# Retimed tail of the second sweep: per-block step lags, a doubled root buffer with its semaphores, and a later place for the h products in sweep one

A Trainium2 kernel in raw Bass, reviewed for correctness before it was run.

## The reference

~~~python
import numpy as np
import jax
import jax.numpy as jnp
def _softmax(x, axis=-1):
    return jax.nn.softmax(x, axis=axis)
def _gelu(x):
    return jax.nn.gelu(x, approximate=True)
def _silu(x):
    return jax.nn.silu(x)
def _sigmoid(x):
    return jax.nn.sigmoid(x)
def _layernorm(x, axis=-1, eps=1e-05):
    m = jnp.mean(x, axis=axis, keepdims=True)
    v = jnp.var(x, axis=axis, keepdims=True)
    return (x - m) / jnp.sqrt(v + eps)
def _scatter_add(tgt, idx, src, axis=0):
    return tgt.at[idx].add(src)
def _segment_sum(src, seg, n):
    return jax.ops.segment_sum(src, seg, n)
kernel_name = 'mk_adj_resnorm_d2_adj_r2_2e016f'
def setup_inputs(seed: int=0):
    np.random.seed(seed)
    _w = jnp.asarray
    def _rec_inputs():
        import jax
        import jax.numpy as jnp
        _gk = jax.random.key(seed)
        x = -0.0005207 + 1.001 * jax.random.normal(jax.random.fold_in(_gk, 1), (4096, 128), jnp.float32)
        _w = (1.0 + jnp.arange(4096, dtype=jnp.float32)) ** (-0.5)
        _w = _w / _w.mean()
        _pij = jnp.clip(0.00195312 * _w[:, None] * _w[None, :], 0.0, 1.0)
        _a = jax.random.uniform(jax.random.fold_in(_gk, 2), (4096, 4096)) < _pij
        _a = jnp.logical_or(_a, jnp.eye(4096, dtype=bool))
        _af = _a.astype(jnp.float32)
        _af = _af * jax.random.uniform(jax.random.fold_in(_gk, 3), (4096, 4096), jnp.float32, 0.05, 1)
        adj = _af
        return (x, adj)
    x, adj = _rec_inputs()
    def _L0_gnn_setup():
        import jax, jax.numpy as jnp
        import numpy as np
        N = 4096
        D = 128
        L = 3
        def _cxin_conv(x, a, eps, W, b):
            ax = a @ x
            h = ax + (1.0 + eps[0]) * ax
            for i in range(L):
                h = jax.nn.relu(h @ W[i].T + b[i])
            return h
        key = jax.random.key(seed)
        ks = jax.random.split(key, 8)
        s = 1.0 / np.sqrt(D)
        return {'x1': jax.random.normal(ks[0], (N, D), jnp.float32), 'x2': jax.random.normal(ks[1], (N, D), jnp.float32), 'G1': jax.random.uniform(ks[2], (N, N), jnp.float32), 'G2': jax.random.uniform(ks[3], (N, N), jnp.float32), 'eps1': jnp.zeros((1,), jnp.float32), 'eps2': jnp.zeros((1,), jnp.float32), 'W1': jax.random.normal(ks[4], (L, D, D), jnp.float32) * s, 'b1': jnp.zeros((L, D), jnp.float32), 'W2': jax.random.normal(ks[5], (L, D, D), jnp.float32) * s, 'b2': jnp.zeros((L, D), jnp.float32), 'Wm': jax.random.normal(ks[6], (D, 2 * D), jnp.float32) * (1.0 / np.sqrt(2 * D)), 'bm': jnp.zeros((D,), jnp.float32)}
    _L0_gnn_all = _L0_gnn_setup()
    _L0_gnn_in = {k: v for k, v in _L0_gnn_all.items() if k in ('x2', 'eps1', 'eps2', 'W1', 'b1', 'W2', 'b2', 'Wm', 'bm')}
    del _L0_gnn_all
    def _L1_gnn_setup():
        import jax, jax.numpy as jnp
        import numpy as np
        N = 4096
        F_IN = 128
        F_OUT = 128
        key = jax.random.key(seed)
        k1, k2, k3 = jax.random.split(key, 3)
        H = jax.random.normal(k1, (N, F_IN), dtype=jnp.float32)
        A_tilde = jax.random.uniform(k2, (N, N), dtype=jnp.float32)
        limit = np.sqrt(6.0 / (F_IN + F_OUT)).astype(np.float32)
        W = jax.random.uniform(k3, (F_IN, F_OUT), dtype=jnp.float32, minval=-limit, maxval=limit)
        return {'H': H, 'A_tilde': A_tilde, 'W': W}
    _L1_gnn_all = _L1_gnn_setup()
    _L1_gnn_in = {k: v for k, v in _L1_gnn_all.items() if k in ('W',)}
    del _L1_gnn_all
    return {'x': x, 'adj': adj, 'L0_gnn_x2': _L0_gnn_in['x2'], 'L0_gnn_eps1': _L0_gnn_in['eps1'], 'L0_gnn_eps2': _L0_gnn_in['eps2'], 'L0_gnn_W1': _L0_gnn_in['W1'], 'L0_gnn_b1': _L0_gnn_in['b1'], 'L0_gnn_W2': _L0_gnn_in['W2'], 'L0_gnn_b2': _L0_gnn_in['b2'], 'L0_gnn_Wm': _L0_gnn_in['Wm'], 'L0_gnn_bm': _L0_gnn_in['bm'], 'L1_gnn_W': _L1_gnn_in['W']}
def reference(x, adj, L0_gnn_x2, L0_gnn_eps1, L0_gnn_eps2, L0_gnn_W1, L0_gnn_b1, L0_gnn_W2, L0_gnn_b2, L0_gnn_Wm, L0_gnn_bm, L1_gnn_W):
    import jax
    import jax.numpy as jnp
    def _L0_gnn_ref(x1, x2, G1, G2, eps1, eps2, W1, b1, W2, b2, Wm, bm):
        import jax, jax.numpy as jnp
        import numpy as np
        N = 4096
        D = 128
        L = 3
        def _cxin_conv(x, a, eps, W, b):
            ax = a @ x
            h = ax + (1.0 + eps[0]) * ax
            for i in range(L):
                h = jax.nn.relu(h @ W[i].T + b[i])
            return h
        out1 = _cxin_conv(x1, G1, eps1, W1, b1)
        out2 = _cxin_conv(x2, G2, eps2, W2, b2)
        merged = jnp.concatenate((out1, out2), axis=1)
        return merged @ Wm.T + bm
    def _L1_gnn_ref(H, A_tilde, W):
        import jax, jax.numpy as jnp
        import numpy as np
        N = 4096
        F_IN = 128
        F_OUT = 128
        d_inv_sqrt = jnp.sum(A_tilde, axis=1) ** (-0.5)
        A_norm = d_inv_sqrt[:, None] * A_tilde * d_inv_sqrt[None, :]
        H_next = A_norm @ H @ W
        return jax.nn.relu(H_next)
    x = _layernorm(x + _L0_gnn_ref(x, L0_gnn_x2, adj, adj, L0_gnn_eps1, L0_gnn_eps2, L0_gnn_W1, L0_gnn_b1, L0_gnn_W2, L0_gnn_b2, L0_gnn_Wm, L0_gnn_bm), axis=-1)
    x = _layernorm(x + _L1_gnn_ref(x, adj, L1_gnn_W), axis=-1)
    return x
_drawn_inputs = setup_inputs
def setup_inputs(seed=0):
    import zlib
    import numpy as np
    out = dict(_drawn_inputs(seed))
    spreads = {'L0_gnn_b1': (0.0, 0.1), 'L0_gnn_b2': (0.0, 0.1), 'L0_gnn_bm': (0.0, 0.1)}
    factors = {}
    for name, (base, spread) in spreads.items():
        noise = np.random.default_rng([zlib.crc32(name.encode()), seed]).standard_normal(out[name].shape)
        drawn = base * np.exp(spread * noise) if base else spread * noise
        out[name] = jnp.asarray(drawn.astype(out[name].dtype))
    for name, factor in factors.items():
        out[name] = (out[name] * factor).astype(out[name].dtype)
    return out
~~~

## The kernel before

This version passed the check below.

~~~python
import concourse.bass as bass
from concourse import mybir
F32 = mybir.dt.float32
F32R = mybir.dt.float32r
ALU = mybir.AluOpType
ACT = mybir.ActivationFunctionType
P = 128
N = 4096
D = 128
BLOCK = 512
NB = N // BLOCK
JT = BLOCK // P
UT = 2
UNIT = UT * BLOCK
UPC = JT // UT
UPB = NB * UPC
LAYERS = 3
LN_EPS = 1e-5
EARLY = 2
ORDER = list(range(NB - 1, NB - 1 - EARLY, -1)) + list(range(NB - EARLY))
POS = {b: k for k, b in enumerate(ORDER)}
HB = NB - EARLY
RAW_SLOTS = 8
SPLIT_SLOTS = 4
SWEEP2 = [(i, [b for b in range(min(i, HB), NB)]) for i in range(NB)]
UNITS2 = [(i, b, u) for i, blocks in SWEEP2 for b in blocks for u in range(UPC)]
N1 = NB * UPB
FIRST = [min(m for m, x in enumerate(UNITS2) if x[0] == i) for i in range(NB)]
LAST = [max(m for m, x in enumerate(UNITS2) if x[0] == i) for i in range(NB)]
AGG_LAG, OUT_LAG, RELU_LAG, ADD_LAG, STATS_LAG, MOMENTS_LAG = 4, 4, 8, 10, 11, 12
SQRT_LAG, ROOT_LAG, RSTD_LAG, NORM_LAG = 14, 15, 16, 18
STEPS2 = len(UNITS2) + NORM_LAG + 1
PAIRS = NB // 2
SPLIT2 = [(pair, br) for pair in (3, 0, 1) for br in range(2)] + \
    [(None, s) for s in range(SPLIT_SLOTS)] + [(2, br) for br in range(2)]
SPLIT2_SLOTS = len(SPLIT2)
FREED_BY = [max(POS[2 * pair], POS[2 * pair + 1]) * UPC + UPC - 1 if pair is not None
            else UPB - SPLIT_SLOTS + s for pair, s in SPLIT2]
PRE = 6
PRE_AFTER = {FREED_BY[m] + SPLIT_SLOTS: [q for q in range(PRE) if FREED_BY[q] == FREED_BY[m]]
             for m in range(PRE)}
N7 = (NB - 1) * UPB
TAIL = []
for u in range(UPB):
    TAIL += [("turn", u)] + [("sweep2", m) for m in PRE_AFTER.get(u, [])]
TAIL += [("sweep2", m) for m in range(PRE, len(UNITS2))]
AT_TURN = {u: N7 + k for k, (kind, u) in enumerate(TAIL) if kind == "turn"}
AT_SWEEP2 = {m: N7 + k for k, (kind, m) in enumerate(TAIL) if kind == "sweep2"}
W_LAYER = [[(3 * br + l) * D for l in range(LAYERS)] for br in range(2)]
W_MERGE = [6 * D, 7 * D]
W_GCN = 8 * D
B_LAYER = [[3 * br + l for l in range(LAYERS)] for br in range(2)]
TURNS = (NB - 2) // 2
HID_STEPS = 2 * (LAYERS + 1)
MLP_STEPS = 2 * LAYERS
def build(nc, adj, x1, x2, weights, biases, eps, bm, out):
    from contextlib import ExitStack
    with ExitStack() as ctx:
        def sb(name, shape, dt=F32):
            return ctx.enter_context(nc.sbuf_tensor(name, shape, dt))
        def bank(name):
            return ctx.enter_context(nc.psum_tensor(name, [P, BLOCK], F32))
        def sem(name):
            return ctx.enter_context(nc.semaphore(name))
        x_hi = [sb(f"x{br}_hi", [P, NB * BLOCK], F32R) for br in range(2)]
        x_lo = [sb(f"x{br}_lo", [P, NB * BLOCK], F32R) for br in range(2)]
        hs_hi = sb("hs_hi", [P, NB * BLOCK], F32R)
        hs_lo = sb("hs_lo", [P, NB * BLOCK], F32R)
        res = sb("res", [P, NB * BLOCK])
        part = sb("part", [P, NB * BLOCK])
        raw = sb("raw", [P, RAW_SLOTS * UNIT])
        a_hi = sb("a_hi", [P, SPLIT_SLOTS * UNIT], F32R)
        a_lo = sb("a_lo", [P, SPLIT_SLOTS * UNIT], F32R)
        rowacc = sb("rowacc", [P, UNIT])
        rowsum = sb("rowsum", [P, BLOCK])
        hid = [sb(f"hid{br}", [P, BLOCK]) for br in range(2)]
        wts = sb("wts", [P, 9 * D])
        bias = sb("bias", [P, 6])
        gain = sb("gain", [P, 2])
        bm_all = sb("bm_all", [P, D])
        ones = sb("ones", [P, 1])
        dinv = sb("dinv", [P, NB * JT])
        stats = [sb(f"stats{q}", [P, JT * 6]) for q in range(2)]
        meanvar = [sb(f"meanvar{q}", [P, JT * 2]) for q in range(2)]
        rstd = [sb(f"rstd{q}", [P, JT]) for q in range(2)]
        shift = [sb(f"shift{q}", [P, JT]) for q in range(2)]
        root = sb("root", [P, 3 * JT])
        dcur = sb("dcur", [P, JT])
        sum_bank = [[bank(f"sum{par}{br}") for br in range(2)] for par in range(2)]
        ah_bank = bank("ah")
        mlp_bank = [bank(f"mlp{br}") for br in range(2)]
        mix_bank = bank("mix")
        ah2_bank = [sum_bank[0][0], ah_bank]
        z_bank = [sum_bank[0][1], sum_bank[1][1]]
        s_x = [sem(f"x_loaded{k}") for k in range(NB)]
        s_xh = sem("x_hi_ready")
        s_xp = sem("x_parts_ready")
        s_res = sem("x_plus_bm")
        s_w = sem("weights_loaded")
        s_ones = sem("ones_ready")
        s_gain = sem("gain_ready")
        s_raw = [sem(f"raw_loaded{s}") for s in range(RAW_SLOTS)]
        s_hi = sem("a_hi_ready")
        s_lo = sem("a_lo_ready")
        s_used = sem("split_slots_free")
        s_acc = sem("rowacc_step")
        s_hid = sem("hidden_ready")
        s_mlp = sem("layer_done")
        s_deg = sem("degree_done")
        s_dinv = sem("dinv_ready")
        s_mix = sem("mix_done")
        s_ln = sem("ln_step")
        s_h = sem("h_ready")
        s_part = sem("part_saved")
        s_agg = sem("agg_ready")
        s_z = sem("z_done")
        s_relu = sem("relu_ready")
        s_ln2 = [sem(f"ln2_step{q}") for q in range(2)]
        s_root = sem("root_step")
        s_tick = sem("vector_tick")
        s_shift = sem("shift_ready")
        s_sqrt = sem("sqrt_done")
        s_fin = sem("result_ready")
        s_out = sem("last_stored")
        s_out_pool = sem("others_stored")
        block = ctx.enter_context(nc.Block())
        LN_STEPS = 6
        LN2_STEPS = 4
        ROOT_STEPS = 4
        def slot(n):
            return raw[:, (n % RAW_SLOTS) * UNIT:(n % RAW_SLOTS + 1) * UNIT]
        def split(s):
            return a_hi, a_lo, slice((s % SPLIT_SLOTS) * UNIT, (s % SPLIT_SLOTS + 1) * UNIT)
        def split2(m):
            pair, s = SPLIT2[m % SPLIT2_SLOTS]
            if pair is None:
                return split(s)
            return x_hi[s], x_lo[s], slice(pair * UNIT, (pair + 1) * UNIT)
        def free2(m):
            if m < SPLIT2_SLOTS:
                return SPLIT_SLOTS + N7 + FREED_BY[m] + 1
            return SPLIT_SLOTS + N1 + m - SPLIT2_SLOTS + 1
        def loads(n):
            return 16 * (n // RAW_SLOTS + 1)
        def cols(t, b, n=1):
            return t[:, b * BLOCK:(b + n) * BLOCK]
        def stage(k):
            return cols(part, k)
        @block.sync
        def _(sp):
            def load_x(k):
                sp.dma_start(cols(res, ORDER[k]), x1[ORDER[k]]).then_inc(s_x[k], 16)
                sp.dma_start(stage(k), x2[ORDER[k]]).then_inc(s_x[k], 16)
            load_x(0)
            for n in range(UPB):
                if n >= RAW_SLOTS:
                    sp.wait_ge(s_lo, n - RAW_SLOTS + 1)
                sp.dma_start(slot(n), adj[n]).then_inc(s_raw[n % RAW_SLOTS], 16)
                if n == 0:
                    load_x(1)
                if n == 4:
                    sp.dma_start(wts[:, :], weights).then_inc(s_w, 16)
                if n % UPC == UPC - 1 and n // UPC + 2 < NB:
                    load_x(n // UPC + 2)
            with sp.Fori(UPB // RAW_SLOTS, N7 // RAW_SLOTS) as turn:
                for s in range(RAW_SLOTS):
                    n = turn * RAW_SLOTS + s
                    sp.wait_ge(s_lo, turn * RAW_SLOTS + (s - RAW_SLOTS + 1))
                    sp.dma_start(slot(s), adj[bass.ds(n, 1)].rearrange("a p f -> p (a f)"))\
                      .then_inc(s_raw[s], 16)
            for n, (kind, k) in enumerate(TAIL, N7):
                if kind == "turn":
                    source = N7 + k
                else:
                    i, b, u = UNITS2[k]
                    source = i * UPB + POS[b] * UPC + u
                sp.wait_ge(s_lo, n - RAW_SLOTS + 1)
                sp.dma_start(slot(n), adj[source]).then_inc(s_raw[n % RAW_SLOTS], 16)
            sp.wait_ge(s_fin, NB)
            sp.dma_start(out[NB - 1], cols(res, NB - 1)).then_inc(s_out, 16)
            sp.wait_ge(s_out, 16)
        @block.gpsimd
        def _(pool):
            pool.memset(ones[:, :], 1.0).then_inc(s_ones, 1)
            pool.wait_ge(s_w, 64)
            pool.wait_ge(s_xp, 2 * NB)
            for b in range(NB):
                r = cols(res, b).rearrange("p (t d) -> p t d", d=D)
                pool.tensor_tensor(r, r, bm_all[:, None, :].to_broadcast([P, JT, D]),
                                   ALU.add).then_inc(s_res, 1)
            for i in range(NB - 1):
                pool.wait_ge(s_fin, i + 1)
                pool.dma_start(out[i], cols(res, i)).then_inc(s_out_pool, 16)
            pool.wait_ge(s_out_pool, 16 * (NB - 1))
        @block.scalar
        def _(act):
            act.dma_start(bias[:, :], biases).then_inc(s_w, 16)
            act.dma_start(bm_all[:, :], bm.to_broadcast([P, D])).then_inc(s_w, 16)
            act.dma_start(gain[:, :], eps.to_broadcast([P, 2])).then_inc(s_w, 16)
            def high(s, loaded, free, to):
                hi, _, c = to
                act.wait_ge(s_raw[s % RAW_SLOTS], loaded)
                act.wait_ge(s_used, free)
                nc.scalar.activation(hi[:, c], slot(s), ACT.Copy).then_inc(s_hi, 1)
            def high2(m):
                high(AT_SWEEP2[m], loads(AT_SWEEP2[m]), free2(m), split2(m))
            def sums_out(m, par):
                act.wait_ge(s_used, (m + 1) * UPB + SPLIT_SLOTS)
                for br in range(2):
                    nc.scalar.activation(hid[br][:, :], sum_bank[par][br][:, :], ACT.Identity,
                                         scale=gain[:, br:br + 1]).then_inc(s_hid, 1)
            def relus(m, l):
                for br in range(2):
                    act.wait_ge(s_mlp, m * MLP_STEPS + (2 * l + br + 1))
                    c = B_LAYER[br][l]
                    nc.scalar.activation(hid[br][:, :], mlp_bank[br][:, :], ACT.Relu,
                                         bias=bias[:, c:c + 1]).then_inc(s_hid, 1)
            def save_part(m):
                nc.scalar.activation(part[:, bass.ds(m * BLOCK, BLOCK)], ah_bank[:, :],
                                     ACT.Copy).then_inc(s_part, 1)
            def x_high(q):
                k, br = q // 2, q % 2
                act.wait_ge(s_x[k], 32)
                nc.scalar.activation(cols(x_hi[br], ORDER[k]), cols(res, ORDER[k]) if br == 0 else stage(k),
                                     ACT.Copy).then_inc(s_xh, 1)
            def block_turn(g, par, has_part=lambda step: step(), last=False):
                for u in range(UPB):
                    if last:
                        high(AT_TURN[u], loads(AT_TURN[u]), g * UPB + u + 1, split(u))
                        for m in PRE_AFTER.get(u, []):
                            high2(m)
                    else:
                        high(u, g * loads(UPB - 1) + loads(u), g * UPB + (u + 1), split(u))
                    if isinstance(g, int) and g == 0 and u + 2 < 2 * NB:
                        x_high(u + 2)
                    if isinstance(g, int) and g == 0:
                        continue
                    if u == 2:
                        sums_out(g - 1, 1 - par)
                    if u == 3:
                        relus(g - 1, 0)
                        square_root((g - 1) * 2)
                    if u == 4:
                        relus(g - 1, 1)
                        relus(g - 1, 2)
                        has_part(lambda: save_part(g - 1))
                    if u == 6:
                        square_root((g - 1) * 2 + 1)
            def square_root(call):
                act.wait_ge(s_root, call * ROOT_STEPS + 1)
                nc.scalar.activation(root[:, JT:2 * JT], root[:, 0:JT], ACT.Sqrt).then_inc(s_sqrt, 1)
            def not_first(step):
                with act.If(turn > 0):
                    step()
            act.sem_inc(s_part, 1)
            x_high(0)
            x_high(1)
            block_turn(0, 0)
            act.wait_ge(s_gain, 1)
            with act.Fori(0, TURNS) as turn:
                block_turn(turn * 2 + 1, 1, not_first)
                block_turn(turn * 2 + 2, 0)
            block_turn(NB - 1, 1, last=True)
            for m in range(PRE, STEPS2):
                if m < len(UNITS2):
                    high2(m)
                if m == PRE + 2:
                    sums_out(NB - 1, 1)
                    save_part(NB - 1)
                if m == PRE + 3:
                    relus(NB - 1, 0)
                    square_root((NB - 1) * 2)
                if m == PRE + 4:
                    relus(NB - 1, 1)
                    relus(NB - 1, 2)
                if m == PRE + 8:
                    square_root((NB - 1) * 2 + 1)
                for i in range(NB):
                    if LAST[i] + RELU_LAG == m:
                        act.wait_ge(s_z, i + 1)
                        if i >= 2:
                            act.wait_ge(s_ln2[i % 2], LN2_STEPS * (i // 2 - 1) + 1)
                        for t in range(JT):
                            o = (i % 2) * BLOCK + t * P
                            c = i * JT + t
                            ins = nc.scalar.activation(rowacc[:, o:o + D], z_bank[i % 2][:, t * D:(t + 1) * D],
                                                       ACT.Relu, scale=dinv[:, c:c + 1])
                        ins.then_inc(s_relu, 1)
                    if LAST[i] + SQRT_LAG == m:
                        square_root(2 * NB + i)
                    if LAST[i] + NORM_LAG == m:
                        act.wait_ge(s_shift, i + 1)
                        for t in range(JT):
                            r = res[:, i * BLOCK + t * D:i * BLOCK + (t + 1) * D]
                            ins = nc.scalar.activation(r, r, ACT.Identity, bias=shift[i % 2][:, t:t + 1],
                                                       scale=rstd[i % 2][:, t:t + 1])
                        ins.then_inc(s_fin, 1)
        @block.vector
        def _(dve):
            def x_low(q):
                k, br = q // 2, q % 2
                dve.wait_ge(s_xh, q + 1)
                nc.vector.tensor_tensor(cols(x_lo[br], ORDER[k]), cols(res, ORDER[k]) if br == 0 else stage(k),
                                        cols(x_hi[br], ORDER[k]).bitcast(F32), ALU.subtract).then_inc(s_xp, 1)
            def low(n, s, to):
                hi, lo, c = to
                dve.wait_ge(s_hi, n + 1)
                nc.vector.tensor_tensor(lo[:, c], slot(s), hi[:, c].bitcast(F32),
                                        ALU.subtract).then_inc(s_lo, 1)
            def low2(m):
                n = AT_SWEEP2[m]
                dve.wait_ge(s_raw[n % RAW_SLOTS], loads(n))
                low(n, n, split2(m))
            value, sroot, fix = root[:, 0:JT], root[:, JT:2 * JT], root[:, 2 * JT:3 * JT]
            def invert(call, r):
                base = call * ROOT_STEPS + 1
                dve.wait_ge(s_sqrt, call + 1)
                nc.vector.reciprocal(r, sroot).then_inc(s_root, 1)
                dve.wait_ge(s_root, base + 1)
                nc.vector.tensor_tensor(fix, r, r, ALU.mult).then_inc(s_root, 1)
            def newton(call, r, done):
                base = call * ROOT_STEPS + 1
                dve.wait_ge(s_root, base + 2)
                nc.vector.scalar_tensor_tensor(out=fix, in0=fix, scalar=-0.5, in1=value,
                                               op0=ALU.mult, op1=ALU.mult).then_inc(s_root, 1)
                dve.wait_ge(s_root, base + 3)
                nc.vector.scalar_tensor_tensor(out=r, in0=fix, scalar=1.5, in1=r,
                                               op0=ALU.add, op1=ALU.mult).then_inc(done, 1)
            def degree_value(m):
                dve.wait_ge(s_deg, m + 1)
                nc.vector.tensor_copy(value, mix_bank[:, 0:JT]).then_inc(s_root, 1)
            def degree(m):
                invert(m * 2, dcur[:, :])
                newton(m * 2, dcur[:, :], s_dinv)
                dve.wait_ge(s_dinv, 2 * m + 1)
                nc.vector.tensor_copy(dinv[:, bass.ds(m * JT, JT)], dcur[:, :]).then_inc(s_dinv, 1)
            def statistics(r, s, base, q=0):
                dve.wait_ge(s, base + 1)
                dve.sem_inc(s_tick)
                for t in range(JT):
                    ins = nc.vector.bn_stats(stats[q][:, 6 * t:6 * t + 6], r(t))
                ins.then_inc(s, 1)
            def moments(s, base, q=0):
                dve.wait_ge(s, base + 2)
                dve.sem_inc(s_tick)
                for t in range(JT):
                    ins = nc.vector.bn_aggr(meanvar[q][:, 2 * t:2 * t + 2], stats[q][:, 6 * t:6 * t + 6])
                ins.then_inc(s, 1)
                dve.wait_ge(s, base + 3)
                nc.vector.tensor_scalar(value, meanvar[q][:, 1:2 * JT:2], LN_EPS, None, ALU.add)\
                  .then_inc(s_root, 1)
            def h_rows(m):
                return lambda t: res[:, bass.ds(m * BLOCK + t * D, D)]
            def h_add(m):
                dve.wait_ge(s_mix, m + 1)
                dve.wait_ge(s_res, NB)
                r = res[:, bass.ds(m * BLOCK, BLOCK)]
                nc.vector.tensor_tensor(r, mix_bank[:, :], r, ALU.add).then_inc(s_ln, 1)
            def h_normalise(m):
                r = h_rows(m)
                dve.wait_ge(s_ln, m * LN_STEPS + 4)
                for t in range(JT):
                    ins = nc.vector.tensor_scalar(r(t), r(t), meanvar[0][:, 2 * t:2 * t + 1],
                                                  rstd[0][:, t:t + 1], ALU.subtract, ALU.mult)
                ins.then_inc(s_ln, 1)
            def h_high(m):
                r = h_rows(m)
                dve.wait_ge(s_ln, m * LN_STEPS + 5)
                for t in range(JT):
                    ins = nc.vector.tensor_scalar(hs_hi[:, bass.ds(m * BLOCK + t * D, D)], r(t),
                                                  dcur[:, t:t + 1], None, ALU.mult)
                ins.then_inc(s_ln, 1)
            def h_low(m):
                r = h_rows(m)
                dve.wait_ge(s_ln, m * LN_STEPS + 6)
                for t in range(JT):
                    c = bass.ds(m * BLOCK + t * D, D)
                    ins = nc.vector.scalar_tensor_tensor(
                        out=hs_lo[:, c], in0=r(t), scalar=dcur[:, t:t + 1], in1=hs_hi[:, c].bitcast(F32),
                        op0=ALU.mult, op1=ALU.subtract)
                ins.then_inc(s_h, 1)
            def make_h(m):
                base = m * LN_STEPS
                h_add(m)
                statistics(h_rows(m), s_ln, base)
                moments(s_ln, base)
                invert(m * 2 + 1, rstd[0][:, :])
                newton(m * 2 + 1, rstd[0][:, :], s_ln)
                h_normalise(m)
                h_high(m)
                h_low(m)
            ACC_STEPS = UPB + 1
            def block_turn(g, last=False):
                for u in range(UPB):
                    n = AT_TURN[u] if last else g * UPB + u
                    s = n if last else u
                    dve.wait_ge(s_raw[s % RAW_SLOTS], loads(s) if last else g * loads(UPB - 1) + loads(u))
                    if u == 0:
                        if not isinstance(g, int) or g > 0:
                            dve.wait_ge(s_acc, g * ACC_STEPS)
                        nc.vector.tensor_copy(rowacc[:, :], slot(s)).then_inc(s_acc, 1)
                    else:
                        dve.wait_ge(s_acc, g * ACC_STEPS + u)
                        nc.vector.tensor_tensor(rowacc[:, :], rowacc[:, :], slot(s), ALU.add)\
                          .then_inc(s_acc, 1)
                    if u == UPB - 1:
                        dve.wait_ge(s_acc, g * ACC_STEPS + UPB)
                        nc.vector.tensor_tensor(rowsum[:, :], rowacc[:, 0:BLOCK], rowacc[:, BLOCK:UNIT],
                                                ALU.add).then_inc(s_acc, 1)
                    low(n, s, split(u))
                    if last:
                        for m in PRE_AFTER.get(u, []):
                            low2(m)
                    if isinstance(g, int) and g == 0:
                        if u + 2 < 2 * NB:
                            x_low(u + 2)
                        continue
                    if u == 3:
                        degree_value(g - 1)
                    if u == 4:
                        degree(g - 1)
                    if u == 5:
                        make_h(g - 1)
            x_low(0)
            x_low(1)
            block_turn(0)
            dve.wait_ge(s_w, 64)
            nc.vector.tensor_scalar(gain[:, :], gain[:, :], 1.0, 1.0, ALU.add, ALU.add).then_inc(s_gain, 1)
            with dve.Fori(0, TURNS) as turn:
                block_turn(turn * 2 + 1)
                block_turn(turn * 2 + 2)
            block_turn(NB - 1, last=True)
            def aggregate(i):
                dve.wait_ge(s_used, SPLIT_SLOTS + N1 + LAST[i] + 1)
                if i >= 2:
                    dve.wait_ge(s_z, i - 1)
                if i == 0:
                    nc.vector.tensor_copy(hid[0][:, :], ah2_bank[0][:, :]).then_inc(s_agg, 1)
                else:
                    dve.wait_ge(s_part, i + 1)
                    nc.vector.tensor_tensor(hid[i % 2][:, :], ah2_bank[i % 2][:, :], cols(part, i),
                                            ALU.add).then_inc(s_agg, 1)
            def result(i):
                return lambda t: res[:, i * BLOCK + t * D:i * BLOCK + (t + 1) * D]
            h = NB - 1
            for m in range(PRE, STEPS2):
                if m < len(UNITS2):
                    low2(m)
                if m == PRE + 3:
                    degree_value(NB - 1)
                if m == PRE + 4:
                    degree(NB - 1)
                if m == PRE + 5:
                    h_add(h)
                if m == PRE + 6:
                    statistics(h_rows(h), s_ln, h * LN_STEPS)
                if m == PRE + 7:
                    moments(s_ln, h * LN_STEPS)
                if m == PRE + 8:
                    invert(h * 2 + 1, rstd[0][:, :])
                if m == PRE + 9:
                    newton(h * 2 + 1, rstd[0][:, :], s_ln)
                if m == PRE + 10:
                    h_normalise(h)
                if m == PRE + 11:
                    h_high(h)
                if m == PRE + 12:
                    h_low(h)
                for i in range(NB):
                    q, base = i % 2, LN2_STEPS * (i // 2)
                    lag = m - LAST[i]
                    if lag == AGG_LAG:
                        aggregate(i)
                    if lag == ADD_LAG:
                        dve.wait_ge(s_relu, i + 1)
                        o = (i % 2) * BLOCK
                        nc.vector.tensor_tensor(cols(res, i), rowacc[:, o:o + BLOCK], cols(res, i), ALU.add)\
                          .then_inc(s_ln2[q], 1)
                    if lag == STATS_LAG:
                        statistics(result(i), s_ln2[q], base, q)
                    if lag == MOMENTS_LAG:
                        moments(s_ln2[q], base, q)
                    if lag == ROOT_LAG:
                        if i >= 2:
                            dve.wait_ge(s_fin, i - 1)
                        invert(2 * NB + i, rstd[q][:, :])
                    if lag == RSTD_LAG:
                        newton(2 * NB + i, rstd[q][:, :], s_ln2[q])
                        dve.wait_ge(s_ln2[q], base + 4)
                        nc.vector.scalar_tensor_tensor(out=shift[q][:, :], in0=meanvar[q][:, 0:2 * JT:2], scalar=-1.0,
                                                       in1=rstd[q][:, :], op0=ALU.mult, op1=ALU.mult)\
                          .then_inc(s_shift, 1)
        @block.tensor
        def _(pe):
            pe.sem_inc(s_used, SPLIT_SLOTS)
            def product(acc, w_hi, w_lo, j, at, half, first, last, open_end=False):
                hi, lo, c = at
                wc = slice(j * P, (j + 1) * P)
                ac = slice(c.start + half * BLOCK, c.start + (half + 1) * BLOCK)
                nc.tensor.matmul(acc[:, :], w_hi[:, wc], hi[:, ac], start=first, stop=False,
                                 skip_group_check=open_end)
                nc.tensor.matmul(acc[:, :], w_hi[:, wc], lo[:, ac], start=False, stop=False,
                                 skip_group_check=open_end)
                return nc.tensor.matmul(acc[:, :], w_lo[:, wc], hi[:, ac], start=False, stop=last,
                                        skip_group_check=open_end)
            def degree(m):
                for t in range(JT):
                    mm = nc.tensor.matmul(mix_bank[:, t:t + 1], rowsum[:, t * P:(t + 1) * P], ones[:, :],
                                          start=True, stop=True)
                mm.then_inc(s_deg, 1)
            def layer(m, l):
                for br in range(2):
                    pe.wait_ge(s_hid, m * HID_STEPS + (2 * l + br + 1))
                    c = W_LAYER[br][l]
                    nc.tensor.matmul(mlp_bank[br][:, :], wts[:, c:c + D], hid[br][:, :],
                                     start=True, stop=True).then_inc(s_mlp, 1)
            def merge(m):
                pe.wait_ge(s_hid, (m + 1) * HID_STEPS)
                pe.wait_ge(s_dinv, 2 * m + 2)
                for t in range(JT):
                    for br in range(2):
                        mm = nc.tensor.matmul(mix_bank[:, t * D:(t + 1) * D], hid[br][:, t * P:(t + 1) * P],
                                              wts[:, W_MERGE[br]:W_MERGE[br] + D],
                                              start=(br == 0), stop=(br == 1))
                mm.then_inc(s_mix, 1)
            MLP_AT = {0: lambda m: degree(m), 1: lambda m: layer(m, 0), 2: lambda m: layer(m, 1),
                      3: lambda m: layer(m, 2), 4: lambda m: merge(m)}
            def block_turn(g, par, h_ready, last=False):
                for u in range(UPB):
                    k, b = u // UPC, ORDER[u // UPC]
                    j0 = b * JT + (u % UPC) * UT
                    if u % UPC == 0:
                        pe.wait_ge(s_xp, 2 * k + 2)
                    pe.wait_ge(s_lo, AT_TURN[u] + 1 if last else g * UPB + (u + 1))
                    def products_h():
                        pe.wait_ge(s_h, b + 1)
                        if b == 0 and u % UPC == 0:
                            pe.wait_ge(s_part, g)
                        for half in range(UT):
                            product(ah_bank, hs_hi, hs_lo, j0 + half, split(u), half,
                                    b == 0 and u % UPC == 0 and half == 0,
                                    u % UPC == UPC - 1 and half == UT - 1, open_end=True)
                    if b < HB:
                        h_ready(b, products_h)
                    for half in range(UT):
                        for br in range(2):
                            mm = product(sum_bank[par][br], x_hi[br], x_lo[br], j0 + half, split(u), half,
                                         u == 0 and half == 0, u == UPB - 1 and half == UT - 1)
                        if half == UT - 1:
                            mm.then_inc(s_used, 1)
                        if u * UT + half in MLP_AT and not (isinstance(g, int) and g == 0):
                            MLP_AT[u * UT + half](g - 1)
            def in_turn(first):
                def h_ready(b, step):
                    least = (b - first) // 2
                    if least < 0:
                        step()
                    else:
                        with pe.If(turn > least):
                            step()
                return h_ready
            block_turn(0, 0, lambda b, step: None)
            pe.wait_ge(s_ones, 1)
            pe.wait_ge(s_w, 64)
            with pe.Fori(0, TURNS) as turn:
                block_turn(turn * 2 + 1, 1, in_turn(1))
                block_turn(turn * 2 + 2, 0, in_turn(2))
            block_turn(NB - 1, 1, lambda b, step: step(), last=True)
            def out_product(i):
                pe.wait_ge(s_agg, i + 1)
                if i >= 2:
                    pe.wait_ge(s_relu, i - 1)
                for t in range(JT):
                    mm = nc.tensor.matmul(z_bank[i % 2][:, t * D:(t + 1) * D], hid[i % 2][:, t * P:(t + 1) * P],
                                          wts[:, W_GCN:W_GCN + D], start=True, stop=True)
                mm.then_inc(s_z, 1)
            for m, (i, b, u) in enumerate(UNITS2):
                j0 = b * JT + u * UT
                if m == FIRST[i]:
                    if i == 1:
                        pe.wait_ge(s_part, NB)
                    if i >= 2:
                        pe.wait_ge(s_agg, i - 1)
                pe.wait_ge(s_h, b + 1)
                pe.wait_ge(s_lo, AT_SWEEP2[m] + 1)
                for half in range(UT):
                    mm = product(ah2_bank[i % 2], hs_hi, hs_lo, j0 + half, split2(m), half,
                                 m == FIRST[i] and half == 0, m == LAST[i] and half == UT - 1)
                    if half == UT - 1:
                        mm.then_inc(s_used, 1)
                    if m * UT + half in MLP_AT:
                        MLP_AT[m * UT + half](NB - 1)
                for q in range(NB):
                    if LAST[q] + OUT_LAG == m:
                        out_product(q)
            for q in range(NB):
                if LAST[q] + OUT_LAG >= len(UNITS2):
                    out_product(q)
def kernel(x, adj, L0_gnn_x2, L0_gnn_eps1, L0_gnn_eps2, L0_gnn_W1, L0_gnn_b1, L0_gnn_W2, L0_gnn_b2,
           L0_gnn_Wm, L0_gnn_bm, L1_gnn_W):
    import numpy as np
    import concourse.bacc as bacc
    from concourse.bass_utils import run_bass_kernel_spmd
    def c(a):
        return np.ascontiguousarray(np.asarray(a))
    def by_tile(a):
        return c(np.asarray(a).reshape(NB, JT, P, D).transpose(0, 2, 1, 3).reshape(NB, P, BLOCK))
    a = np.asarray(adj).reshape(NB, BLOCK, NB, UPC, UT, P)[:, :, ORDER]
    units = c(a.transpose(0, 2, 3, 5, 4, 1).reshape(N1, P, UNIT))
    w1, w2, wm = np.asarray(L0_gnn_W1), np.asarray(L0_gnn_W2), np.asarray(L0_gnn_Wm)
    weights = c(np.concatenate([*(w.T for w in w1), *(w.T for w in w2), wm[:, :D].T, wm[:, D:].T,
                                np.asarray(L1_gnn_W)], axis=1))
    arrays = {
        "adj": units, "x1": by_tile(x), "x2": by_tile(L0_gnn_x2), "weights": weights,
        "biases": c(np.concatenate([np.asarray(L0_gnn_b1).T, np.asarray(L0_gnn_b2).T], axis=1)),
        "eps": c(np.concatenate([np.asarray(L0_gnn_eps1), np.asarray(L0_gnn_eps2)])[None, :]),
        "bm": c(np.asarray(L0_gnn_bm)[None, :]),
    }
    nc = bacc.Bacc("TRN2", target_bir_lowering=False, num_devices=1)
    args = [nc.dram_tensor(name, a.shape, F32, kind="ExternalInput").ap() for name, a in arrays.items()]
    args.append(nc.dram_tensor("out", (NB, P, BLOCK), F32, kind="ExternalOutput").ap())
    build(nc, *args)
    r = run_bass_kernel_spmd(nc, [arrays], core_ids=[0])
    out = r.results[0]["out"]
    return np.ascontiguousarray(out.reshape(NB, P, JT, D).transpose(0, 2, 1, 3).reshape(N, D))
~~~

## The change

The end of the kernel is a serial chain of aggregate, output product, relu, layer norm and store for the last row blocks, and the change shortens it. Each block gets its own lags through `LAGS` and `STEP_AT`, with tighter ones for the last three blocks. So that neighbouring blocks can overlap their square-root work, `root`, `s_root` and `s_sqrt` become pairs indexed by block parity, and `end_root` numbers the calls. In sweep one the h products move behind three of the unit's four sum products, so TensorE has work to do before it waits for `s_h`.

~~~diff
--- before.py
+++ after.py
@@ -26,11 +26,15 @@
 UNITS2 = [(i, b, u) for i, blocks in SWEEP2 for b in blocks for u in range(UPC)]
 N1 = NB * UPB
 FIRST = [min(m for m, x in enumerate(UNITS2) if x[0] == i) for i in range(NB)]
 LAST = [max(m for m, x in enumerate(UNITS2) if x[0] == i) for i in range(NB)]
-AGG_LAG, OUT_LAG, RELU_LAG, ADD_LAG, STATS_LAG, MOMENTS_LAG = 4, 4, 8, 10, 11, 12
-SQRT_LAG, ROOT_LAG, RSTD_LAG, NORM_LAG = 14, 15, 16, 18
-STEPS2 = len(UNITS2) + NORM_LAG + 1
+STEP_NAMES = ("aggregate", "out", "relu", "add", "stats", "moments", "sqrt", "root", "rstd", "norm")
+LAGS = {i: (4, 4, 8, 10, 11, 12, 14, 15, 16, 18) for i in range(NB)}
+LAGS[NB - 3] = (4, 4, 8, 9, 10, 11, 12, 13, 14, 15)
+LAGS[NB - 2] = (4, 4, 6, 7, 8, 9, 10, 11, 12, 13)
+LAGS[NB - 1] = (1, 1, 4, 5, 6, 7, 8, 9, 10, 11)
+STEP_AT = {i: {name: LAST[i] + lag for name, lag in zip(STEP_NAMES, LAGS[i])} for i in range(NB)}
+STEPS2 = max(at["norm"] for at in STEP_AT.values()) + 1
 PAIRS = NB // 2
 SPLIT2 = [(pair, br) for pair in (3, 0, 1) for br in range(2)] + \
     [(None, s) for s in range(SPLIT_SLOTS)] + [(2, br) for br in range(2)]
 SPLIT2_SLOTS = len(SPLIT2)
@@ -83,9 +87,9 @@
         stats = [sb(f"stats{q}", [P, JT * 6]) for q in range(2)]
         meanvar = [sb(f"meanvar{q}", [P, JT * 2]) for q in range(2)]
         rstd = [sb(f"rstd{q}", [P, JT]) for q in range(2)]
         shift = [sb(f"shift{q}", [P, JT]) for q in range(2)]
-        root = sb("root", [P, 3 * JT])
+        root = [sb(f"root{q}", [P, 3 * JT]) for q in range(2)]
         dcur = sb("dcur", [P, JT])
         sum_bank = [[bank(f"sum{par}{br}") for br in range(2)] for par in range(2)]
         ah_bank = bank("ah")
         mlp_bank = [bank(f"mlp{br}") for br in range(2)]
@@ -115,19 +119,21 @@
         s_agg = sem("agg_ready")
         s_z = sem("z_done")
         s_relu = sem("relu_ready")
         s_ln2 = [sem(f"ln2_step{q}") for q in range(2)]
-        s_root = sem("root_step")
+        s_root = [sem(f"root_step{q}") for q in range(2)]
         s_tick = sem("vector_tick")
         s_shift = sem("shift_ready")
-        s_sqrt = sem("sqrt_done")
+        s_sqrt = [sem(f"sqrt_done{q}") for q in range(2)]
         s_fin = sem("result_ready")
         s_out = sem("last_stored")
         s_out_pool = sem("others_stored")
         block = ctx.enter_context(nc.Block())
         LN_STEPS = 6
         LN2_STEPS = 4
         ROOT_STEPS = 4
+        def end_root(i):
+            return (2 * NB, 0)[i % 2] + i // 2, i % 2
         def slot(n):
             return raw[:, (n % RAW_SLOTS) * UNIT:(n % RAW_SLOTS + 1) * UNIT]
         def split(s):
             return a_hi, a_lo, slice((s % SPLIT_SLOTS) * UNIT, (s % SPLIT_SLOTS + 1) * UNIT)
@@ -245,11 +251,11 @@
                         relus(g - 1, 2)
                         has_part(lambda: save_part(g - 1))
                     if u == 6:
                         square_root((g - 1) * 2 + 1)
-            def square_root(call):
-                act.wait_ge(s_root, call * ROOT_STEPS + 1)
-                nc.scalar.activation(root[:, JT:2 * JT], root[:, 0:JT], ACT.Sqrt).then_inc(s_sqrt, 1)
+            def square_root(call, q=0):
+                act.wait_ge(s_root[q], call * ROOT_STEPS + 1)
+                nc.scalar.activation(root[q][:, JT:2 * JT], root[q][:, 0:JT], ACT.Sqrt).then_inc(s_sqrt[q], 1)
             def not_first(step):
                 with act.If(turn > 0):
                     step()
             act.sem_inc(s_part, 1)
@@ -275,9 +281,10 @@
                     relus(NB - 1, 2)
                 if m == PRE + 8:
                     square_root((NB - 1) * 2 + 1)
                 for i in range(NB):
-                    if LAST[i] + RELU_LAG == m:
+                    at = STEP_AT[i]
+                    if at["relu"] == m:
                         act.wait_ge(s_z, i + 1)
                         if i >= 2:
                             act.wait_ge(s_ln2[i % 2], LN2_STEPS * (i // 2 - 1) + 1)
                         for t in range(JT):
@@ -285,11 +292,11 @@
                             c = i * JT + t
                             ins = nc.scalar.activation(rowacc[:, o:o + D], z_bank[i % 2][:, t * D:(t + 1) * D],
                                                        ACT.Relu, scale=dinv[:, c:c + 1])
                         ins.then_inc(s_relu, 1)
-                    if LAST[i] + SQRT_LAG == m:
-                        square_root(2 * NB + i)
-                    if LAST[i] + NORM_LAG == m:
+                    if at["sqrt"] == m:
+                        square_root(*end_root(i))
+                    if at["norm"] == m:
                         act.wait_ge(s_shift, i + 1)
                         for t in range(JT):
                             r = res[:, i * BLOCK + t * D:i * BLOCK + (t + 1) * D]
                             ins = nc.scalar.activation(r, r, ACT.Identity, bias=shift[i % 2][:, t:t + 1],
@@ -310,29 +317,31 @@
             def low2(m):
                 n = AT_SWEEP2[m]
                 dve.wait_ge(s_raw[n % RAW_SLOTS], loads(n))
                 low(n, n, split2(m))
-            value, sroot, fix = root[:, 0:JT], root[:, JT:2 * JT], root[:, 2 * JT:3 * JT]
-            def invert(call, r):
+            value = [root[q][:, 0:JT] for q in range(2)]
+            sroot = [root[q][:, JT:2 * JT] for q in range(2)]
+            fix = [root[q][:, 2 * JT:3 * JT] for q in range(2)]
+            def invert(r, call, q=0):
                 base = call * ROOT_STEPS + 1
-                dve.wait_ge(s_sqrt, call + 1)
-                nc.vector.reciprocal(r, sroot).then_inc(s_root, 1)
-                dve.wait_ge(s_root, base + 1)
-                nc.vector.tensor_tensor(fix, r, r, ALU.mult).then_inc(s_root, 1)
-            def newton(call, r, done):
+                dve.wait_ge(s_sqrt[q], call + 1)
+                nc.vector.reciprocal(r, sroot[q]).then_inc(s_root[q], 1)
+                dve.wait_ge(s_root[q], base + 1)
+                nc.vector.tensor_tensor(fix[q], r, r, ALU.mult).then_inc(s_root[q], 1)
+            def newton(r, done, call, q=0):
                 base = call * ROOT_STEPS + 1
-                dve.wait_ge(s_root, base + 2)
-                nc.vector.scalar_tensor_tensor(out=fix, in0=fix, scalar=-0.5, in1=value,
-                                               op0=ALU.mult, op1=ALU.mult).then_inc(s_root, 1)
-                dve.wait_ge(s_root, base + 3)
-                nc.vector.scalar_tensor_tensor(out=r, in0=fix, scalar=1.5, in1=r,
+                dve.wait_ge(s_root[q], base + 2)
+                nc.vector.scalar_tensor_tensor(out=fix[q], in0=fix[q], scalar=-0.5, in1=value[q],
+                                               op0=ALU.mult, op1=ALU.mult).then_inc(s_root[q], 1)
+                dve.wait_ge(s_root[q], base + 3)
+                nc.vector.scalar_tensor_tensor(out=r, in0=fix[q], scalar=1.5, in1=r,
                                                op0=ALU.add, op1=ALU.mult).then_inc(done, 1)
             def degree_value(m):
                 dve.wait_ge(s_deg, m + 1)
-                nc.vector.tensor_copy(value, mix_bank[:, 0:JT]).then_inc(s_root, 1)
+                nc.vector.tensor_copy(value[0], mix_bank[:, 0:JT]).then_inc(s_root[0], 1)
             def degree(m):
-                invert(m * 2, dcur[:, :])
-                newton(m * 2, dcur[:, :], s_dinv)
+                invert(dcur[:, :], m * 2)
+                newton(dcur[:, :], s_dinv, m * 2)
                 dve.wait_ge(s_dinv, 2 * m + 1)
                 nc.vector.tensor_copy(dinv[:, bass.ds(m * JT, JT)], dcur[:, :]).then_inc(s_dinv, 1)
             def statistics(r, s, base, q=0):
                 dve.wait_ge(s, base + 1)
@@ -346,10 +355,10 @@
                 for t in range(JT):
                     ins = nc.vector.bn_aggr(meanvar[q][:, 2 * t:2 * t + 2], stats[q][:, 6 * t:6 * t + 6])
                 ins.then_inc(s, 1)
                 dve.wait_ge(s, base + 3)
-                nc.vector.tensor_scalar(value, meanvar[q][:, 1:2 * JT:2], LN_EPS, None, ALU.add)\
-                  .then_inc(s_root, 1)
+                nc.vector.tensor_scalar(value[q], meanvar[q][:, 1:2 * JT:2], LN_EPS, None, ALU.add)\
+                  .then_inc(s_root[q], 1)
             def h_rows(m):
                 return lambda t: res[:, bass.ds(m * BLOCK + t * D, D)]
             def h_add(m):
                 dve.wait_ge(s_mix, m + 1)
@@ -383,10 +392,10 @@
                 base = m * LN_STEPS
                 h_add(m)
                 statistics(h_rows(m), s_ln, base)
                 moments(s_ln, base)
-                invert(m * 2 + 1, rstd[0][:, :])
-                newton(m * 2 + 1, rstd[0][:, :], s_ln)
+                invert(rstd[0][:, :], m * 2 + 1)
+                newton(rstd[0][:, :], s_ln, m * 2 + 1)
                 h_normalise(m)
                 h_high(m)
                 h_low(m)
             ACC_STEPS = UPB + 1
@@ -456,37 +465,37 @@
                     statistics(h_rows(h), s_ln, h * LN_STEPS)
                 if m == PRE + 7:
                     moments(s_ln, h * LN_STEPS)
                 if m == PRE + 8:
-                    invert(h * 2 + 1, rstd[0][:, :])
+                    invert(rstd[0][:, :], h * 2 + 1)
                 if m == PRE + 9:
-                    newton(h * 2 + 1, rstd[0][:, :], s_ln)
+                    newton(rstd[0][:, :], s_ln, h * 2 + 1)
                 if m == PRE + 10:
                     h_normalise(h)
                 if m == PRE + 11:
                     h_high(h)
                 if m == PRE + 12:
                     h_low(h)
                 for i in range(NB):
                     q, base = i % 2, LN2_STEPS * (i // 2)
-                    lag = m - LAST[i]
-                    if lag == AGG_LAG:
+                    at = STEP_AT[i]
+                    if at["aggregate"] == m:
                         aggregate(i)
-                    if lag == ADD_LAG:
+                    if at["add"] == m:
                         dve.wait_ge(s_relu, i + 1)
                         o = (i % 2) * BLOCK
                         nc.vector.tensor_tensor(cols(res, i), rowacc[:, o:o + BLOCK], cols(res, i), ALU.add)\
                           .then_inc(s_ln2[q], 1)
-                    if lag == STATS_LAG:
+                    if at["stats"] == m:
                         statistics(result(i), s_ln2[q], base, q)
-                    if lag == MOMENTS_LAG:
+                    if at["moments"] == m:
                         moments(s_ln2[q], base, q)
-                    if lag == ROOT_LAG:
+                    if at["root"] == m:
                         if i >= 2:
                             dve.wait_ge(s_fin, i - 1)
-                        invert(2 * NB + i, rstd[q][:, :])
-                    if lag == RSTD_LAG:
-                        newton(2 * NB + i, rstd[q][:, :], s_ln2[q])
+                        invert(rstd[q][:, :], *end_root(i))
+                    if at["rstd"] == m:
+                        newton(rstd[q][:, :], s_ln2[q], *end_root(i))
                         dve.wait_ge(s_ln2[q], base + 4)
                         nc.vector.scalar_tensor_tensor(out=shift[q][:, :], in0=meanvar[q][:, 0:2 * JT:2], scalar=-1.0,
                                                        in1=rstd[q][:, :], op0=ALU.mult, op1=ALU.mult)\
                           .then_inc(s_shift, 1)
@@ -539,12 +548,12 @@
                         for half in range(UT):
                             product(ah_bank, hs_hi, hs_lo, j0 + half, split(u), half,
                                     b == 0 and u % UPC == 0 and half == 0,
                                     u % UPC == UPC - 1 and half == UT - 1, open_end=True)
-                    if b < HB:
-                        h_ready(b, products_h)
                     for half in range(UT):
                         for br in range(2):
+                            if b < HB and half == UT - 1 and br == 1:
+                                h_ready(b, products_h)
                             mm = product(sum_bank[par][br], x_hi[br], x_lo[br], j0 + half, split(u), half,
                                          u == 0 and half == 0, u == UPB - 1 and half == UT - 1)
                         if half == UT - 1:
                             mm.then_inc(s_used, 1)
@@ -590,12 +599,12 @@
                         mm.then_inc(s_used, 1)
                     if m * UT + half in MLP_AT:
                         MLP_AT[m * UT + half](NB - 1)
                 for q in range(NB):
-                    if LAST[q] + OUT_LAG == m:
+                    if STEP_AT[q]["out"] == m:
                         out_product(q)
             for q in range(NB):
-                if LAST[q] + OUT_LAG >= len(UNITS2):
+                if STEP_AT[q]["out"] >= len(UNITS2):
                     out_product(q)
 def kernel(x, adj, L0_gnn_x2, L0_gnn_eps1, L0_gnn_eps2, L0_gnn_W1, L0_gnn_b1, L0_gnn_W2, L0_gnn_b2,
            L0_gnn_Wm, L0_gnn_bm, L1_gnn_W):
     import numpy as np
~~~

## The check

The check is the build for the chip, then a run in the instruction-level simulator with its race detector on. The run must end, and the outputs must be finite and agree with the reference within bounds. The ways it can end:

A. it passes
B. a data race: two accesses to the same memory (SBUF, PSUM or DRAM) that nothing orders, a PSUM bank conflict among them
C. a semaphore race: a wait that different increments can meet, or an increment or clear that is not ordered with a wait and can change what the wait sees
D. deadlock or hang: instructions wait on each other for ever, whether the build finds the cycle, the simulator stops, or the run times out
E. NaN or inf turns up in an output or on the way
F. wrong values: finite, but they differ from the reference by more than the check allows
G. a read of memory that was never written or still holds another tile's data, or an access out of bounds
H. the build refuses the kernel: no space, an operand or instruction that the hardware rules do not allow, or a check of the builder such as low-precision accumulation
I. the chip stops the program with an error

## The review, before the run

**Schedule.** `LAST` is 15, 29, 41, 51, 59, 65, 69, 73, which gives these steps:
- Block 4: add 69, stats 70, moments 71, sqrt 73, root 74, rstd 75, norm 77.
- Block 5: relu 73, add 74, stats 75, moments 76, sqrt 77, root 78, rstd 79, norm 80.
- Block 6: relu 75, add 76, stats 77, moments 78, sqrt 79, root 80, rstd 81, norm 82.
- Block 7: aggregate 74, relu 77, add 78, stats 79, moments 80, sqrt 81, root 82, rstd 83, norm 84.

**`s_ln2[q]` (least trusted).** It was not given new numbering. Each block adds four (add, stats, moments, newton), and the waits assume that block i's four all precede block i+2's first.
- Parity 0 holds: block 4's rstd is step 75 and block 6's add is step 76.
- Parity 1 does not: block 7's add is step 78 and block 5's rstd is step 79.
- For block 5, `base` is 8. Add, stats and moments bring `s_ln2[1]` to 11. Block 7's add then makes it 12, and block 5's newton makes it 13.
- After newton, `dve.wait_ge(s_ln2[q], base + 4)` asks for 12. Block 7's add has already supplied that, so the wait no longer covers newton's final write `out=r` into `rstd[1]`.
- The next instruction, which writes `shift[q]`, reads `in1=rstd[q][:, :]`. This is a Vector read directly after a Vector write with no effective wait.
- The Trainium skill's page "VectorE: DVE Perf Modes" states that the drain between Vector instructions does not make a same-engine read-after-write safe. The kernel guards every other such pair with a semaphore.
- In the old schedule block 5's rstd was step 81 and block 7's add was step 83, so 12 did mean newton.

The increments to 12 and 13 are themselves ordered: newton waits on `s_root[1]` steps issued after the add. The count is therefore deterministic, and what breaks is the order of the two `rstd[1]` accesses. Later waits on this semaphore (13, 14, 15, 16) are met by the right instructions.

**Root buffers.** Parity 0 has calls 0–15 from sweep one and 16–19 from blocks 0, 2, 4, 6. Parity 1 has calls 0–3. Each call makes four `s_root[q]` increments and one `s_sqrt[q]` increment, matching `call * ROOT_STEPS + 1` and `call + 1`. No two calls of one parity overlap: block 5's rstd is 79 and block 7's moments is 80. The new argument order of `invert` and `newton` matches every caller.

**`stats`, `meanvar`, `rstd`, `shift`.** Block 7's moments overwrite `meanvar[1]` after waiting for its own stats, which follow block 5's shift in Vector order. Root of block i waits `s_fin >= i - 1`, so the norm of i-2 has finished with `rstd` and `shift`. Safe.

**`rowacc`, `hid`, z banks.** Relu 7 waits `s_ln2[1] >= 9`, which is block 5's add. Aggregate 7 waits for all 74 units and `s_z >= 6`. `out_product(7)` waits `s_relu >= 6`. Safe.

**Sweep one on TensorE.** `products_h` still precedes the unit's last matmul, which carries `s_used`. The split slot and `ah_bank` therefore stay covered for ScalarE's next split and for `save_part`. The h group and the sum groups are in different banks. The degree, layer and merge steps finish by unit 2, before the first h wait at unit 4.

**Deadlock.** Following steps 73–84 across ScalarE, VectorE and TensorE, each wait points at an earlier step or an earlier item of the same step. `out_product(6)` runs at 73 and `out_product(7)` after the loop, once each.

**Space and inputs.** `root1` adds 48 bytes per partition to about 212,500, under 208 KiB. `root[1]` is written by moments before anything reads it. Formulas and dtypes are unchanged.

Chances: A 7%, B 83%, C 5%, D 1%, E 1%, F 1%, G 1%, H 1%, I 0%.
Forecast: B.

## The result

The version failed with a data race.

~~~text
RaceCondition: Single-core race (core 0)
READ(rstd1) without proper synchronization with prior op WRITE(rstd1) which is DVE instruction #719, but this READ is only synchronized with DVE instructions through #718.
Prior Instruction I-2507 : DVE TensorScalarPtr wait:S[root_step1]>=12 out=[dt.float32@rstd1_set:[[4, 128], [1, 4]]] in=[dt.float32@root1_set+8:[[12, 128], [1, 4]], 1.5, dt.float32@rstd1_set:[[4, 128], [1, 4]]] op0=AluOpType.add reverse0=False op1=AluOpType.mult reverse1=False apply_transpose=False is_tensor_scalar_addr=False is_scalar_tensor_tensor=True is_tensor_tensor_scan=False negate_second_output=False  update:S[ln2_step1]++1
Current Instruction I-2509 : DVE TensorScalarPtr wait:S[ln2_step1]>=12 out=[dt.float32@shift1_set:[[4, 128], [1, 4]]] in=[dt.float32@meanvar1_set:[[8, 128], [2, 4]], -1, dt.float32@rstd1_set:[[4, 128], [1, 4]]] op0=AluOpType.mult reverse0=False op1=AluOpType.mult reverse1=False apply_transpose=False is_tensor_scalar_addr=False is_scalar_tensor_tensor=True is_tensor_tensor_scan=False negate_second_output=False  update:S[shift_ready]++1
~~~

## The repair

A later version passed the same check. Against the failing version:

~~~diff
--- before.py
+++ after.py
@@ -29,9 +29,9 @@
 LAST = [max(m for m, x in enumerate(UNITS2) if x[0] == i) for i in range(NB)]
 STEP_NAMES = ("aggregate", "out", "relu", "add", "stats", "moments", "sqrt", "root", "rstd", "norm")
 LAGS = {i: (4, 4, 8, 10, 11, 12, 14, 15, 16, 18) for i in range(NB)}
-LAGS[NB - 3] = (4, 4, 8, 9, 10, 11, 12, 13, 14, 15)
+LAGS[NB - 3] = (4, 4, 7, 8, 9, 10, 11, 11, 12, 13)
 LAGS[NB - 2] = (4, 4, 6, 7, 8, 9, 10, 11, 12, 13)
-LAGS[NB - 1] = (1, 1, 4, 5, 6, 7, 8, 9, 10, 11)
+LAGS[NB - 1] = (1, 1, 3, 5, 6, 7, 8, 9, 10, 11)
 STEP_AT = {i: {name: LAST[i] + lag for name, lag in zip(STEP_NAMES, LAGS[i])} for i in range(NB)}
 STEPS2 = max(at["norm"] for at in STEP_AT.values()) + 1
 PAIRS = NB // 2
~~~

## Why

**The lines.** `LAGS[NB - 3] = (4, 4, 8, 9, 10, 11, 12, 13, 14, 15)` and `LAGS[NB - 1] = (1, 1, 4, 5, 6, 7, 8, 9, 10, 11)` put two blocks of the same parity into an order that the numbering of `s_ln2` does not allow. That numbering is `base = LN2_STEPS * (i // 2)`, with one increment each for add, statistics, moments and newton. It assumes that block i makes all four before block i+2 makes its first.

**The arithmetic.** `LAST[5]` is 65 and `LAST[7]` is 73. Block 5 adds at step 74, takes statistics at 75 and moments at 76, inverts at 78 and runs newton at 79. Block 7 adds at step 78. Blocks 1 and 3 leave `s_ln2[1]` at 8, so the order on the Vector engine is:

- Steps 74, 75 and 76, block 5: the count reaches 9, 10 and 11.
- Step 78: block 5's `invert` is issued first, without touching this semaphore. Block 7's add then makes the count 12.
- Step 79: block 5's `newton` writes `rstd[1]` and will make the count 13. The following `dve.wait_ge(s_ln2[q], base + 4)` asks for 8 + 4 = 12.

The wait can be met by block 7's add, so it says nothing about newton's last write. The next instruction reads `in1=rstd[q][:, :]` to form `shift[q]`.

The tool message fits block 5. `end_root(5)` gives call 2, whose `base + 3` is 2·4 + 1 + 3 = 12, and the writer waits for `S[root_step1]>=12`. The reader waits for `S[ln2_step1]>=12`. "Through #718" fits newton's preceding `fix` instruction, whose increment the writer itself waited for. The writer, #719, is not covered.

In the version before, block 5's newton was at step 81 and block 7's add at step 83, so 12 did mean newton. Parity 0 keeps that order in the failing version too: block 4's newton is at step 75 and block 6's add at step 76.

**The repair.** `LAGS[NB - 3]` becomes `(4, 4, 7, 8, 9, 10, 11, 11, 12, 13)`. Block 5's newton moves to step 77, and block 7's add stays at 78. Count 12 is again made by newton and 13 by block 7's add. This cures the race, because the unchanged wait now covers the write. The cure rests on the lag numbers alone: nothing printed asserts the order, so another retiming could break it again.

The entry that decides is `rstd`. With newton at 77, invert cannot stay at 78, since newton would then wait for counts that invert makes later. The earlier `root` keeps invert before newton. By the code, the other earlier steps, `norm` included, are not needed for this fault. The change in `LAGS[NB - 1]`, relu 4 to 3, moves a ScalarE step and leaves every `s_ln2[1]` increment where it was, so it has no part in the cure.

By the code, a smaller repair would be `rstd` lag 13 for block 5 alone (not run). Newton would be at step 78, after block 5's invert and before block 7's add, because the loop visits i = 5 before i = 7.

The doubled `root`, `end_root` and the later `products_h` are unchanged in the version that passed, so they are not the cause. The two `LAGS` lines were not run separately.

## On a chip

It could do harm: the Trainium skill's page "VectorE: DVE Perf Modes" says that the drain between Vector instructions does not make a read after a write on the same engine safe. By the code, the wait for 12 can be satisfied by block 7's add, so it does not order newton's write before the read. By the code, a stale read would most likely give `shift` the reciprocal before its Newton correction while ScalarE uses the corrected `rstd` as scale, a small error in block 5's rows. No chip run is shown.

## The review in hindsight

The review named the fault and the right letter. The deciding step was to lay out the steps of the last blocks as numbers and test the unstated assumption of the numbering: "the waits assume that block i's four all precede block i+2's first." It then counted 11, 12 and 13 on `s_ln2[1]` and saw that "Block 7's add has already supplied that".

Checking the two parities separately mattered, since parity 0 holds with one step to spare. It also kept the count (deterministic) apart from the memory order (broken), which led to B rather than C.

Two details are loose. "newton waits on `s_root[1]` steps issued after the add" holds only for newton's second wait, for 12. Its first wait, for 11, is met by block 5's `invert`, issued in step 78 before block 7's add. The conclusion stands. The wait for 13, by block 7's statistics, is met by block 5's newton rather than by block 7's add; it still covers the add, because the count cannot be 13 without the add's increment.

## What to carry to other kernels

When a software pipeline is retimed, list for each shared counting semaphore its increments in the new issue order, and check which instruction makes each awaited value. A count split by parity still mixes every second block, so under a fixed numbering like this one the last increment of block i must come before the first of block i+2. For a wait on one's own engine, check that its count cannot be reached before the write it guards has finished. On the Vector engine, program order does not replace that wait.
